# A change to a kernel

A Trainium2 kernel in Tile for eight cores. Each change is traced through the code before it is run; then its result is given, and at the end why.

## The inputs

From the reference program:

~~~python
kernel_name = 'mk_pixart_seq_d1_seqx_r4_846424'
~~~

The reference program's inputs, by name, type and shape, before any split over the cores:

~~~text
x: bfloat16 [32, 256, 256]
cond_1024: bfloat16 [32, 256]
ctx_1024: bfloat16 [32, 256, 256]
L0_xcond_W_mod: bfloat16 [256, 1536]
L0_xcond_b_mod: bfloat16 [1536]
L0_xcond_W_qkv: bfloat16 [256, 768]
L0_xcond_b_qkv: bfloat16 [768]
L0_xcond_W_proj: bfloat16 [256, 256]
L0_xcond_b_proj: bfloat16 [256]
L0_xcond_W_qc: bfloat16 [256, 256]
L0_xcond_b_qc: bfloat16 [256]
L0_xcond_W_kvc: bfloat16 [256, 512]
L0_xcond_b_kvc: bfloat16 [512]
L0_xcond_W_cproj: bfloat16 [256, 256]
L0_xcond_b_cproj: bfloat16 [256]
L0_xcond_W_mlp1: bfloat16 [256, 1024]
L0_xcond_b_mlp1: bfloat16 [1024]
L0_xcond_W_mlp2: bfloat16 [1024, 256]
L0_xcond_b_mlp2: bfloat16 [256]
~~~

## The kernel

This version passes the check below.

~~~python
import numpy as np
from concourse import bass, mybir
from concourse.kernels.custom_comms.mesh import tile_mesh_allgather_device
BF = mybir.dt.bfloat16
F32 = mybir.dt.float32
ACT = mybir.ActivationFunctionType
ALU = mybir.AluOpType
ET = mybir.EngineType
LN_EPS = 1e-6
NB = 4
EXP_SET = "natural_log_exp_and_others"
GELU_SET = "gelu_apprx_tanh_and_others"
P = "L0_xcond_"
def input_shard_spec():
    s = ("core_a", "core_b", "hbm")
    return {"x": (s, None, None), "ctx_1024": (s, None, None), "cond_1024": (s, None)}
class Kern:
    def __init__(self, tc, ins, outs):
        self.tc, self.nc, self.ins, self.out = tc, tc.nc, ins, outs[0]
    def w(self, name):
        return self.ins[P + name]
    def load_w(self, eng, name, cols=None):
        src = self.w(name)
        K, N = src.shape
        k = K // 128
        t = self.const.tile([128, k, N], BF, name="sb_" + name)
        eng.dma_start(out=t[:], in_=src.rearrange("(k p) n -> p k n", p=128))
        return t
    def setup(self):
        nc, tc, ins = self.nc, self.tc, self.ins
        c = self.const
        nc.scalar.preload_act_table_set(EXP_SET)
        self.ident = c.tile([128, 128], BF, name="ident")
        nc.gpsimd.memset(self.ident[:], 1.0)
        nc.gpsimd.affine_select(out=self.ident[:], in_=self.ident[:], pattern=[[-1, 128]], compare_op=ALU.is_equal, fill=0.0,
                                base=0, channel_multiplier=1)
        self.warm = c.tile([128, 512], BF, name="warm")
        nc.vector.memset(self.warm[:], 0.0)
        self.mhalf = c.tile([128, 2], F32, name="mhalf")
        nc.vector.memset(self.mhalf[:], -0.5)
        self.epsc = c.tile([128, 1], F32, name="epsc")
        nc.vector.memset(self.epsc[:], LN_EPS)
        self.ones = c.tile([1, 256], BF, name="ones")
        nc.vector.memset(self.ones[:], 1.0)
        mk = c.tile([128, 4, 2, 16], BF, name="mk_src")
        nc.vector.memset(mk[:], 0.0)
        nc.vector.memset(mk[:, :, 0, :], 1.0)
        self.mk = mk
        x, ctx, wmod = ins["x"], ins["ctx_1024"], self.w("W_mod")
        x0 = c.tile([128, 1, 2, 256], BF, name="x0")
        xr = c.tile([128, NB - 1, 2, 256], BF, name="xr")
        c0 = c.tile([128, 1, 2, 256], BF, name="c0")
        cr = c.tile([128, NB - 1, 2, 256], BF, name="cr")
        self.x = [x0[:, 0]] + [xr[:, b] for b in range(NB - 1)]
        self.ctx = [c0[:, 0]] + [cr[:, b] for b in range(NB - 1)]
        def tok(src, lo, hi):
            return src[lo:hi].rearrange("b (t p) h -> p b t h", p=128)
        nc.sync.dma_start(out=x0[:], in_=tok(x, 0, 1))
        self.cond = c.tile([2 * NB, 128], BF, name="cond")
        nc.scalar.dma_start(out=self.cond[:], in_=ins["cond_1024"].rearrange("b (k c) -> (b k) c", c=128))
        self.Wmod = c.tile([128, 2, 1536], BF, name="Wmod")
        nc.sync.dma_start(out=self.Wmod[:, :, 0:512], in_=wmod[:, 0:512].rearrange("(k p) n -> p k n", p=128))
        self.rowsA = c.tile([16, 128], BF, name="rowsA")
        nc.scalar.dma_start(out=self.rowsA[0:12, :], in_=self.w("b_mod").rearrange("(r c) -> r c", c=128))
        nc.scalar.dma_start(out=self.rowsA[12:14, :], in_=self.w("b_qkv")[0:256].rearrange("(r c) -> r c", c=128))
        nc.sync.dma_start(out=self.rowsA[14:16, :], in_=self.w("b_qc").rearrange("(r c) -> r c", c=128))
        self.Wqkv = self.load_w(nc.sync, "W_qkv")
        self.brow = {}
        def row(eng, n, lo, hi):
            t = c.tile([1, hi - lo], BF, name=f"row_{n}{lo}")
            eng.dma_start(out=t[:], in_=self.w(n)[lo:hi].unsqueeze(0))
            self.brow[n, lo] = t
        nc.sync.dma_start(out=xr[:], in_=tok(x, 1, NB))
        nc.sync.dma_start(out=self.Wmod[:, :, 512:1536], in_=wmod[:, 512:1536].rearrange("(k p) n -> p k n", p=128))
        self.rowsB = c.tile([12, 128], BF, name="rowsB")
        row(nc.sync, "b_mod", 512, 768)
        row(nc.sync, "b_mod", 1280, 1536)
        row(nc.sync, "b_proj", 0, 256)
        nc.sync.dma_start(out=self.rowsB[0:2, :], in_=self.w("b_qkv")[512:768].rearrange("(r c) -> r c", c=128))
        nc.sync.dma_start(out=self.rowsB[2:4, :], in_=self.w("b_kvc")[256:512].rearrange("(r c) -> r c", c=128))
        nc.sync.dma_start(out=self.rowsB[4:12, :], in_=self.w("b_mlp1").rearrange("(r c) -> r c", c=128))
        self.Wproj = self.load_w(nc.sync, "W_proj")
        self.Wqc = self.load_w(nc.sync, "W_qc")
        nc.sync.dma_start(out=c0[:], in_=tok(ctx, 0, 1))
        self.Wkvc = self.load_w(nc.sync, "W_kvc")
        self.Wcproj = self.load_w(nc.sync, "W_cproj")
        row(nc.sync, "b_cproj", 0, 256)
        self.b2 = c.tile([NB, 256], BF, name="b2")
        nc.sync.dma_start(out=self.b2[:], in_=self.w("b_mlp2")[:].partition_broadcast(NB))
        nc.sync.dma_start(out=cr[:], in_=tok(ctx, 1, NB))
        self.W1 = self.load_w(nc.sync, "W_mlp1")
        self.W2 = self.load_w(nc.sync, "W_mlp2")
        self.vx = {}
        for b in range(NB):
            for a in ("s", "c"):
                t = c.tile([128, 2, 16, 17], BF, name=f"vx{a}{b}")
                nc.gpsimd.memset(t[:, :, :, 16:17], 1.0)
                self.vx[a, b] = t
        self.R = c.tile([128, 2 * NB, 2, 2, 8], F32, name="Rall")
    def masks(self):
        nc, c = self.nc, self.const
        prod = c.tile([128, 128], F32, name="mk_prod")
        nc.vector.tensor_tensor(out=prod[:], in0=self.ident[:], in1=self.mk[:].rearrange("p a b c -> p (a b c)"), op=ALU.mult)
        self.mask = c.tile([128, 2], F32, name="mask")
        nc.vector.reduce_sum(out=self.mask[:, 0:1], in_=prod[:], axis=mybir.AxisListType.X)
        nc.vector.tensor_scalar(out=self.mask[:, 1:2], in0=self.mask[:, 0:1], scalar1=-1.0, scalar2=1.0, op0=ALU.mult, op1=ALU.add)
    def warm_up(self, n):
        ps = self.ps.tile([128, 256], F32, name="pw", tag="ot")
        for _ in range(n):
            self.nc.tensor.matmul(ps[:], lhsT=self.warm[:, 0:128], rhs=self.warm[:, 0:256], start=True, stop=True)
    def silu(self):
        nc, c = self.nc, self.const
        ps = self.ps.tile([128, 2, 256], BF, name="psl", tag="ot")
        cT = ps[:, 0, 0:2 * NB]
        nc.tensor.transpose(cT, self.cond[:], self.ident[0:2 * NB, 0:2 * NB])
        nc.tensor.transpose(ps[:, 0, 16:32], self.rowsA[:], self.ident[0:16, 0:16])
        e = c.tile([128, 2 * NB], F32, name="sl_e")
        nc.scalar.activation(out=e[:], in_=cT, func=ACT.Exp, scale=-1.0)
        nc.vector.tensor_scalar(out=e[:], in0=e[:], scalar1=1.0, scalar2=None, op0=ALU.add)
        nc.vector.reciprocal(out=e[:], in_=e[:])
        self.scT = c.tile([128, NB, 2], BF, name="scT")
        nc.vector.tensor_tensor(out=self.scT[:].rearrange("p b k -> p (b k)"), in0=cT, in1=e[:], op=ALU.mult)
        self.bA = c.tile([128, 16], F32, name="bA")
        nc.vector.tensor_copy(out=self.bA[:], in_=ps[:, 0, 16:32])
    def bias_T(self):
        nc, c = self.nc, self.const
        ps = self.ps.tile([128, 2, 256], BF, name="pbT", tag="ot")
        nc.tensor.transpose(ps[:, 0, 0:12], self.rowsB[:], self.ident[0:12, 0:12])
        self.b1 = c.tile([128, 8], F32, name="b1")
        self.bv = c.tile([128, 4], BF, name="bv")
        nc.vector.tensor_copy(out=self.bv[:], in_=ps[:, 0, 0:4])
        nc.vector.tensor_copy(out=self.b1[:], in_=ps[:, 0, 4:12])
    def mod_cols(self, which):
        nc, c = self.nc, self.const
        base = 0 if which == 0 else 768
        ps = self.ps.tile([128, 256], F32, name="pmod", tag="ot")
        for i in range(4):
            for k in range(2):
                nc.tensor.matmul(ps[:, i * NB:(i + 1) * NB], lhsT=self.Wmod[:, k, base + i * 128: base + (i + 1) * 128],
                                 rhs=self.scT[:, :, k], start=k == 0, stop=k == 1)
        t = c.tile([128, 4, NB], F32, name=f"mod{which}")
        o = base // 128
        nc.vector.tensor_tensor(out=t[:], in0=ps[:, 0:4 * NB].rearrange("p (i b) -> p i b", b=NB),
                                in1=self.bA[:, o:o + 4].unsqueeze(2).to_broadcast([128, 4, NB]), op=ALU.add)
        nc.vector.tensor_scalar(out=t[:, 2:4, :], in0=t[:, 2:4, :], scalar1=1.0, scalar2=None, op0=ALU.add)
        self.mod[which] = t
    def rows_to_all(self, src, n, name):
        d = self.tc.dram_tile([n, src.shape[-1]], BF, name="d_" + name)
        self.nc.sync.dma_start(out=d[:], in_=src)
        return d
    def all_row(self, d, r, name):
        t = self.const.tile([128, d.shape[-1]], BF, name=name)
        self.nc.sync.dma_start(out=t[:], in_=d[r].partition_broadcast(128))
        return t
    def row_mm(self, name, n, terms, bias):
        ps = self.ps.tile([n, 256], F32, name=name, tag="ot")
        for i, (l, r) in enumerate(terms):
            self.nc.tensor.matmul(ps[:], lhsT=l, rhs=r, start=i == 0, stop=False)
        self.nc.tensor.matmul(ps[:], lhsT=self.ones[:, 0:n], rhs=bias, start=False, stop=True)
        return ps
    def gate_rows(self):
        nc, c = self.nc, self.const
        self.rows0 = c.tile([NB, 2, 256], BF, name="rows0")
        self.g0f = c.tile([NB, 256], F32, name="g0f")
        ps = self.row_mm("pg", NB, [(self.scT[:, :, k], self.Wmod[:, k, 512:768]) for k in range(2)], self.brow["b_mod", 512][:])
        nc.vector.tensor_copy(out=self.g0f[:], in_=ps[:])
        nc.gpsimd.tensor_copy(out=self.rows0[:, 0, :], in_=self.g0f[:])
    def gate_rows2(self):
        nc, rows = self.nc, self.rows0
        ps = self.row_mm("pbe", NB, [(self.bv[:, k:k + 1].to_broadcast([128, NB]), self.Wproj[:, k, :]) for k in range(2)],
                         self.brow["b_proj", 0][:])
        nc.vector.tensor_tensor(out=rows[:, 1, :], in0=ps[:], in1=self.g0f[:], op=ALU.mult)
        d = self.rows_to_all(rows[:].rearrange("n a c -> n (a c)"), NB, "rows0")
        self.grow = [self.all_row(d, b, f"grow{b}") for b in range(NB)]
    def gate_apply(self, b):
        nc = self.nc
        g = self.grow[b]
        wg = self.wk.tile([128, 2, 256], BF, name="Wpg", tag="Wpg", bufs=2)
        nc.gpsimd.tensor_tensor(out=wg[:], in0=self.Wproj[:], in1=g[:, 0:256].unsqueeze(1).to_broadcast([128, 2, 256]), op=ALU.mult)
        xb = self.wk.tile([128, 2, 256], F32, name="xb", tag="xb", bufs=2)
        nc.gpsimd.tensor_tensor(out=xb[:], in0=self.x[b], in1=g[:, 256:512].unsqueeze(1).to_broadcast([128, 2, 256]), op=ALU.add)
        self.Wpg[b], self.xb[b] = wg, xb
    def cross_rows(self):
        nc, c = self.nc, self.const
        ps = self.row_mm("pbe", 1, [(self.bv[:, 2 + k:3 + k], self.Wcproj[:, k, :]) for k in range(2)], self.brow["b_cproj", 0][:])
        r = c.tile([1, 256], BF, name="rowc")
        nc.vector.tensor_copy(out=r[:], in_=ps[:])
        self.beffc = self.all_row(self.rows_to_all(r[:], 1, "rowc"), 0, "beffc")
    def mlp_rows(self):
        nc, c = self.nc, self.const
        ps = self.row_mm("pg", NB, [(self.scT[:, :, k], self.Wmod[:, k, 1280:1536]) for k in range(2)], self.brow["b_mod", 1280][:])
        rows = c.tile([NB, 2, 256], BF, name="rows1")
        nc.vector.tensor_copy(out=rows[:, 0, :], in_=ps[:])
        nc.gpsimd.tensor_tensor(out=rows[:, 1, :], in0=self.b2[:], in1=rows[:, 0, :], op=ALU.mult)
        d = self.rows_to_all(rows[:].rearrange("n a c -> n (a c)"), NB, "rows1")
        self.mrow = [self.all_row(d, b, f"mrow{b}") for b in range(NB)]
    def ln_stats(self, src, key, ts=(0, 1)):
        nc, wk = self.nc, self.wk
        if 0 in ts:
            self.lnst[key] = tuple(wk.tile([128, 2, n], F32, name="ln", tag=f"ln{n}", bufs=6) for n in (6, 2, 1))
        st, mv, nm = self.lnst[key]
        for t in ts:
            nc.vector.bn_stats(out=st[:, t, :], in_=src[:, t, :])
        for t in ts:
            nc.vector.bn_aggr(out=mv[:, t, :], in_=st[:, t, :])
        if 1 in ts:
            nc.vector.tensor_scalar(out=nm[:, :, 0], in0=mv[:, :, 0], scalar1=-1.0, scalar2=None, op0=ALU.mult)
    def ln_apply(self, src, key, eng=None, rs_eng=None):
        nc, wk = self.nc, self.wk
        _, mv, nm = self.lnst[key]
        rs = wk.tile([128, 2], F32, name="rs", tag="rs", bufs=6)
        if rs_eng is nc.scalar:
            nc.scalar.activation(out=rs[:], in_=mv[:, :, 1], func=ACT.Ln, bias=self.epsc[:])
            nc.scalar.activation(out=rs[:], in_=rs[:], func=ACT.Exp, scale=-0.5)
        else:
            nc.gpsimd.tensor_scalar(out=rs[:], in0=mv[:, :, 1], scalar1=LN_EPS, scalar2=None, op0=ALU.add)
            nc.gpsimd.tensor_tensor(out=rs[:], in0=rs[:], in1=self.mhalf[:], op=ALU.pow)
        xn = wk.tile([128, 2, 256], BF, name="xn", tag="xn", bufs=6)
        eng = eng or nc.gpsimd
        for t in range(2):
            eng.tensor_scalar(out=xn[:, t, :], in0=src[:, t, :], scalar1=nm[:, t, :], scalar2=rs[:, t:t + 1],
                              op0=ALU.add, op1=ALU.mult)
        self.xn[key] = xn
    def transpose_to(self, key, src, name, mod=None, b=None, bufs=3):
        nc = self.nc
        ps = self.ps.tile([128, 2, 256], BF, name="pT", tag="ot")
        for f in range(2):
            for t in range(2):
                nc.tensor.transpose(ps[:, f, t * 128:(t + 1) * 128], src[:, t, f * 128:(f + 1) * 128], self.ident[:])
        o = self.wk.tile([128, 2, 256], BF, name=name, tag=name, bufs=bufs)
        if mod is None:
            nc.vector.tensor_copy(out=o[:], in_=ps[:])
        else:
            m = self.mod[mod]
            for f in range(2):
                nc.vector.tensor_scalar(out=o[:, f, :], in0=ps[:, f, :], scalar1=m[:, 2 + f, b:b + 1], scalar2=m[:, f, b:b + 1],
                                        op0=ALU.mult, op1=ALU.add)
        self.T[key] = o
    def q_proj(self, key, src, W, col0, bcol):
        nc = self.nc
        q = self.q[key] = self.wk.tile([128, 2, 256], BF, name="qT", tag="qT", bufs=3)
        ps = self.ps.tile([128, 2, 256], F32, name="pq", tag="ot")
        for m in range(2):
            for k in range(2):
                nc.tensor.matmul(ps[:, m, :], lhsT=W[:, k, col0 + m * 128:col0 + (m + 1) * 128], rhs=src[:, k, :], start=k == 0, stop=k == 1)
        for m in range(2):
            b = self.bA[:, bcol + m:bcol + m + 1]
            if key == ("s", 0):
                nc.scalar.activation(out=q[:, m, :], in_=ps[:, m, :], func=ACT.Identity, bias=b)
            else:
                nc.vector.tensor_scalar(out=q[:, m, :], in0=ps[:, m, :], scalar1=b, scalar2=None, op0=ALU.add)
    def k_proj(self, key, src, W, col0):
        nc = self.nc
        a = key[0]
        kz = self.kz[key] = self.wk.tile([128, 2, 512], BF, name="kz", tag="kz" + a, bufs=2 if a == "s" else 4)
        ps = self.ps.tile([128, 512], F32, name="pk", tag="ot")
        for m in range(2):
            for k in range(2):
                nc.tensor.matmul(ps[:, m * 256:(m + 1) * 256], lhsT=W[:, k, col0 + m * 128:col0 + (m + 1) * 128], rhs=src[:, k, :],
                                 start=k == 0, stop=k == 1)
        src, eng = ps, nc.vector
        if a == "c":
            src, eng = self.wk.tile([128, 512], BF, name="kraw", tag="kraw", bufs=2), nc.gpsimd
            nc.vector.tensor_copy(out=src[:], in_=ps[:])
        for par in range(2):
            eng.tensor_scalar(out=kz[:, par, :], in0=src[:], scalar1=self.mask[:, par:par + 1], scalar2=None, op0=ALU.mult)
    def v_proj(self, key, src, W, col0):
        nc = self.nc
        ps = self.ps.tile([128, 2, 256], F32, name="pv", tag="ot")
        for t in range(2):
            for k in range(2):
                nc.tensor.matmul(ps[:, t, :], lhsT=src[:, k, t * 128:(t + 1) * 128], rhs=W[:, k, col0:col0 + 256], start=k == 0, stop=k == 1)
        nc.vector.tensor_copy(out=self.vx[key][:, :, :, 0:16], in_=ps[:].rearrange("p t (h d) -> p t h d", d=16))
    def head_id(self, i):
        f, r = divmod(i, 8)
        par, j = divmod(r, 4)
        return f, par, j
    def scores(self, key, i0, widths):
        nc = self.nc
        q, kz = self.q[key], self.kz[key]
        tiles, where, i = [], {}, i0
        for w in widths:
            ps = self.psc.tile([128, w, 512], F32, name="sc", tag="sc")
            tiles.append((ps, i, w))
            for n in range(w):
                where[i] = ps[:, n]
                i += 1
        for kb in range(2):
            for i in where:
                f, par, j = self.head_id(i)
                nc.tensor.matmul(where[i][:, kb * 256:(kb + 1) * 256],
                                 lhsT=kz[32 * j:32 * j + 32, par, f * 256 + kb * 128:f * 256 + kb * 128 + 128],
                                 rhs=q[32 * j:32 * j + 32, f, :], start=True, stop=True)
        for ps, i, w in tiles:
            pt = self.wk.tile([128, w, 512], BF, name="pt", tag="pt", bufs=12)
            nc.scalar.activation(out=pt[:], in_=ps[:], func=ACT.Exp, scale=0.25)
            for n in range(w):
                self.pt[key, i + n] = pt[:, n]
    def av(self, key, f):
        nc = self.nc
        a, b = key
        o = self.ps.tile([128, 2, 8, 17], F32, name="po", tag="ot")
        for i in range(8 * f, 8 * f + 8):
            _, par, j = self.head_id(i)
            hl = 2 * j + par
            pt = self.pt.pop((key, i))
            for t in range(2):
                for kb in range(2):
                    nc.tensor.matmul(o[:, t, hl, :], lhsT=pt[:, kb * 256 + t * 128:kb * 256 + t * 128 + 128],
                                     rhs=self.vx[key][:, kb, f * 8 + hl, :], start=kb == 0, stop=kb == 1)
        r = self.R[:, (0 if a == "s" else NB) + b, f]
        nc.vector.reciprocal(out=r, in_=o[:, :, :, 16])
        if f == 0:
            self.at[key] = self.wk.tile([128, 2, 256], BF, name="at", tag="at", bufs=3)
        nc.vector.tensor_tensor(out=self.at[key][:, :, f * 128:(f + 1) * 128].rearrange("p t (h d) -> p t h d", d=16),
                                in0=o[:, :, :, 0:16], in1=r.unsqueeze(3).to_broadcast([128, 2, 8, 16]), op=ALU.mult)
    def proj(self, key, nm):
        nc = self.nc
        a, b = key
        W = self.Wpg[b] if a == "s" else self.Wcproj
        src = self.T["at" + a, b]
        ps = self.ps.tile([128, 2, 256], F32, name="pp", tag="ot")
        for t in range(2):
            for k in range(2):
                nc.tensor.matmul(ps[:, t, :], lhsT=src[:, k, t * 128:(t + 1) * 128], rhs=W[:, k, :], start=k == 0, stop=k == 1)
        o = self.wk.tile([128, 2, 256], F32, name=nm, tag=nm, bufs=3 if a == "s" else 2)
        (self.x1 if a == "s" else self.x2)[b] = o
        nc.vector.tensor_tensor(out=o[:], in0=ps[:], in1=(self.xb if a == "s" else self.x1p)[b][:], op=ALU.add)
        self.ln_stats(o, (nm, b))
        self.ln_apply(o, (nm, b), nc.vector if key == ("c", NB - 1) else None)
    def resid(self, key, nm):
        a, b = key
        o = (self.x1 if a == "s" else self.x2)[b]
        p = self.wk.tile([128, 2, 256], F32, name=nm + "p", tag=nm + "p", bufs=4)
        add = self.beffc[:] if a == "s" else self.mrow[b][:, 256:512]
        self.nc.gpsimd.tensor_tensor(out=p[:], in0=o[:], in1=add.unsqueeze(1).to_broadcast([128, 2, 256]), op=ALU.add)
        (self.x1p if a == "s" else self.x2p)[b] = p
    def mlp1(self, bs, g):
        nc = self.nc
        n = len(bs)
        w = 4 // n
        if g == 0:
            for b in bs:
                self.h[b] = self.wk.tile([128, 8, 256], BF, name="hT", tag="hT", bufs=3)
        ps = self.psc.tile([128, 2, 512], F32, name="ph", tag="sc")
        pv = ps[:].rearrange("p a b -> p (a b)").rearrange("p (m i c) -> p m i c", m=w, i=n)
        for mi in range(w):
            m = g * w + mi
            for i, b in enumerate(bs):
                for k in range(2):
                    nc.tensor.matmul(pv[:, mi, i, :], lhsT=self.W1[:, k, m * 128:(m + 1) * 128], rhs=self.T["x2", b][:, k, :],
                                     start=k == 0, stop=k == 1)
                nc.scalar.activation(out=self.h[b][:, m, :], in_=pv[:, mi, i, :], func=ACT.Gelu_apprx_tanh, bias=self.b1[:, m:m + 1])
    def mlp2(self, b, t):
        nc = self.nc
        pv = self.ps.tile([128, 256], F32, name="py", tag="ot")
        for k in range(8):
            nc.tensor.matmul(pv[:], lhsT=self.h[b][:, k, t * 128:(t + 1) * 128], rhs=self.W2[:, k, :], start=k == 0, stop=k == 7)
        y = self.wk.tile([128, 256], F32, name="y0", tag="y0", bufs=4)
        nc.vector.tensor_tensor(out=y[:], in0=pv[:], in1=self.mrow[b][:, 0:256], op=ALU.mult)
        nc.vector.tensor_tensor(out=self.y[:, b, t, :], in0=y[:], in1=self.x2p[b][:, t, :], op=ALU.add)
    def run(self):
        tc, nc = self.tc, self.nc
        for n in "mod Wpg xb lnst xn T q kz pt at x1 x1p x2 x2p h".split():
            setattr(self, n, {})
        self.y = self.const.tile([128, NB, 2, 256], BF, name="yout")
        tasks = []
        def T(name, stages, deps, emit, prio, bank="ot"):
            tasks.append(dict(name=name, stages=stages, deps=deps, emit=emit, prio=prio, bank=bank))
        C = 0.512
        order = [("s", 0), ("s", 1), ("s", 2), ("c", 0), ("s", 3), ("c", 1), ("c", 2), ("c", 3)]
        start = {k: i * 16 for i, k in enumerate(order)}
        load = dict(cond=2600, x0=2300, xr=5800, wmod=3500, wqkv=4700, wmodr=7500, rowsB=8800, wproj=8000, wqc=9800, c0=10200,
                    wkvc=10900, wcproj=11400, cr=12600, w1=14200, w2=15700)
        T("mask", [("DVE", 600)], [], self.masks, -40, None)
        T("warm", [("PE", 2900)], [], lambda: self.warm_up(14), -39)
        T("silu", [("PE", 100), ("ACT", 100), ("DVE", 500)], ["cond"], self.silu, -30)
        T("bT", [("PE", 100), ("DVE", 200)], ["rowsB", "HEAD4"], self.bias_T, 0)
        T("mod0", [("PE", 200), ("DVE", 250)], ["silu", "wmod"], lambda: self.mod_cols(0), -28)
        LN, AP = 960, 1900
        gates = {1: "xT0", 2: "HEAD8", 3: "HEAD32"}
        for b in range(NB):
            pr = start["s", b] - 20
            def lnx(b=b):
                self.ln_stats(self.x[b], ("x", b))
                self.ln_apply(self.x[b], ("x", b), *((nc.vector, nc.scalar) if b == 0 else ()))
            T(f"lnx{b}", [("DVE", LN), ("ACT", 290), ("DVE", 520)] if b == 0 else [("DVE", LN), ("POOL", AP)],
              ["x0"] if b == 0 else ["xr", gates[b]], lnx, pr - (12 if b == 0 else 6), None)
            T(f"xT{b}", [("PE", 512 * C), ("DVE", 640)], [f"lnx{b}", "mod0"], lambda b=b: self.transpose_to(("x", b), self.xn["x", b], "xT", 0, b), pr)
            T(f"ks{b}", [("PE", 1024 * C), ("DVE", 1316)], [f"xT{b}", "wqkv"], lambda b=b: self.k_proj(("s", b), self.T["x", b], self.Wqkv, 256), pr)
            T(f"qs{b}", [("PE", 1024 * C), ("ACT", 540) if b == 0 else ("DVE", 784)], [f"xT{b}", "wqkv"],
              lambda b=b: self.q_proj(("s", b), self.T["x", b], self.Wqkv, 0, 12), pr)
            T(f"vs{b}", [("PE", 1024 * C), ("DVE", 600)], [f"xT{b}", "wqkv"], lambda b=b: self.v_proj(("s", b), self.T["x", b], self.Wqkv, 512), pr + 8)
        T("grow0", [("PE", 768 * C), ("DVE", 330)], ["wmodr", "silu", "HEAD4"], self.gate_rows, 1)
        T("grows", [("PE", 768 * C), ("DVE", 340), ("SP", 5000)], ["bT", "wproj", "grow0", "HEAD4"], self.gate_rows2, 1)
        T("crow", [("PE", 768 * C), ("DVE", 330), ("SP", 5000)], ["bT", "wcproj", "HEAD12"], self.cross_rows, 5)
        T("mrow", [("PE", 768 * C), ("DVE", 330), ("SP", 7000)], ["wmodr", "silu", "HEAD36"], self.mlp_rows, 31)
        T("mod1", [("PE", 200), ("DVE", 250)], ["silu", "wmodr", "HEAD40"], lambda: self.mod_cols(1), 50)
        for b in range(NB):
            T(f"g0{b}", [("POOL", 2200)], ["grows", f"HEAD{start['s', b] + 8}"], lambda b=b: self.gate_apply(b), start["s", b] + 2, None)
            pr = start["c", b] - 14
            def lnc(b=b):
                self.ln_stats(self.ctx[b], ("k", b))
                self.ln_apply(self.ctx[b], ("k", b))
            T(f"lnc{b}", [("DVE", LN), ("POOL", AP)], ["c0" if b == 0 else "cr", f"HEAD{max(start['c', b] - 32, 0)}"], lnc, pr - 6, None)
            T(f"cT{b}", [("PE", 512 * C), ("DVE", 600)], [f"lnc{b}"], lambda b=b: self.transpose_to(("k", b), self.xn["k", b], "cT"), pr)
            T(f"kc{b}", [("PE", 1024 * C), ("DVE", 600), ("POOL", 2100)], [f"cT{b}", "wkvc"], lambda b=b: self.k_proj(("c", b), self.T["k", b], self.Wkvc, 0), pr)
            T(f"vc{b}", [("PE", 1024 * C), ("DVE", 600)], [f"cT{b}", "wkvc"], lambda b=b: self.v_proj(("c", b), self.T["k", b], self.Wkvc, 256), pr + 4)
        for a in "sc":
            for b in range(NB):
                last = (a, b) == ("c", NB - 1)
                pr = start[a, b] + (6 if a == "s" else 10)
                if last:
                    pr = 60
                for f in range(2):
                    T(f"av{a}{b}{f}", [("PE", 840), ("DVE", 500)], [f"E{a}{b}{f * 8 + 7}", f"v{a}{b}"], lambda a=a, b=b, f=f: self.av((a, b), f), pr)
                T(f"aT{a}{b}", [("PE", 512 * C), ("DVE", 600)], [f"av{a}{b}0", f"av{a}{b}1"],
                  lambda a=a, b=b: self.transpose_to(("at" + a, b), self.at[a, b], "aT"), pr)
                nm = "x1" if a == "s" else "x2"
                deps = [f"aT{a}{b}"] + ([f"g0{b}"] if a == "s" else [f"x1p{b}", "wcproj"])
                T(f"{nm}p{b}", [("POOL", 1250)], [f"pj{a}{b}", "crow" if a == "s" else "mrow"], lambda a=a, b=b, nm=nm: self.resid((a, b), nm), pr + 5, None)
                T(f"pj{a}{b}", [("PE", 1024 * C), ("DVE", 610), ("DVE", 890)] + ([("POOL", 850), ("DVE", 640)] if last else [("POOL", AP)]),
                  deps, lambda a=a, b=b, nm=nm: self.proj((a, b), nm), pr)
                md = None if a == "s" else 1
                T(f"{nm}T{b}", [("PE", 512 * C), ("DVE", 620)], [f"pj{a}{b}"] + ([] if a == "s" else ["mod1"]),
                  lambda b=b, nm=nm, md=md: self.transpose_to((nm, b), self.xn[nm, b], nm + "T", md, b), pr)
                if a == "s":
                    T(f"qc{b}", [("PE", 1024 * C), ("DVE", 784)], [f"x1T{b}", "wqc"], lambda b=b: self.q_proj(("c", b), self.T["x1", b], self.Wqc, 0, 14), pr)
        groups = [((0, 1), 112), ((2,), 128), ((3,), 128)]
        gate_at = {}
        for bs, at in groups:
            ng = 4 if len(bs) == 2 else 2
            for g in range(ng):
                T(f"m1{bs[0]}_{g}", [("PE", 2048 * C), ("ACT", 4 * 270)], [f"x2T{b}" for b in bs] + [f"HEAD{at}", "w1", "bT"],
                  lambda bs=bs, g=g: self.mlp1(bs, g), 105 + bs[0], "sc")
            for b in bs:
                for t in range(2):
                    T(f"m2{b}{t}", [("PE", 2048 * C), ("DVE", 670)], [f"m1{bs[0]}_{ng - 1}", f"x2p{b}", "w2"], lambda b=b, t=t: self.mlp2(b, t), 108 + b)
            gate_at.setdefault(at, []).append([f"m1{bs[0]}_{g}" for g in range(ng)])
        with tc.manual_schedule(engines={ET.PE, ET.Activation, ET.DVE, ET.Pool}):
            self.setup()
            self.simulate(tasks, order, gate_at, load)
    def simulate(self, tasks, order, gate_at, load):
        nc = self.nc
        heads = [(k, i) for k in order for i in range(16)]
        NH, LAT = len(heads), 170
        fin = dict(load)
        fin["HEAD0"] = 0
        eng = dict(PE=0.0, DVE=700.0, POOL=1800.0, ACT=1400.0, SP=0.0)
        n = 0
        ring = {"ot": [0.0] * 2, "sc": [0.0] * 3}
        pend = sorted(tasks, key=lambda d: d["prio"])
        gelu_mode = False
        self.log = log = []
        def ready(d):
            r = 0.0
            for nm in d["deps"]:
                if nm not in fin:
                    return None
                r = max(r, fin[nm] + LAT)
            if d["bank"]:
                rg = sorted(ring[d["bank"][:2]])
                r = max(r, rg[0] + LAT)
            return r
        while n < NH or pend:
            t = eng["PE"]
            for m in range(n + 1):
                fin.setdefault(f"HEAD{m}", t)
            tr = None
            if n < NH and not (n in gate_at and any(nm not in fin for g in gate_at[n] for nm in g)):
                (a, b), i = heads[n]
                if f"q{a}{b}" in fin and f"k{a}{b}" in fin:
                    tr = max(fin[f"q{a}{b}"], fin[f"k{a}{b}"], sorted(ring["sc"])[1]) + LAT
            if tr is not None and tr <= t + 50:
                if gelu_mode:
                    nc.scalar.preload_act_table_set(EXP_SET)
                    gelu_mode = False
                    eng["ACT"] += 1300
                self.scores((a, b), i, (2, 2))
                t = eng["PE"] = max(t, tr) + 108 + 270 + 108
                log.append((round(t), f"S{a}{b}:{i}"))
                for w in (2, 2):
                    eng["ACT"] = max(eng["ACT"], t + LAT) + 52 + 426 * w
                    r = ring["sc"]
                    r[r.index(min(r))] = eng["ACT"]
                    for _ in range(w):
                        fin[f"E{a}{b}{i}"] = eng["ACT"]
                        i += 1
                        n += 1
                continue
            best, cand = None, []
            for d in pend:
                r = ready(d)
                if r is None:
                    continue
                e0 = d["stages"][0][0] if d["stages"] else None
                if e0 is None or r <= (t if e0 == "PE" else max(t, eng[e0])) + 30:
                    best = d
                    break
                cand.append(r)
            if best is None:
                nxt = [r for r in cand if r > t] + ([tr] if tr is not None else [])
                assert nxt, ("stuck", t, n, [d["name"] for d in pend])
                gap = min(nxt) - t
                if gap > 300 and min(ring["ot"]) <= t and t > 2000:
                    self.warm_up(int(gap // 200))
                eng["PE"] = min(nxt)
                continue
            d = best
            pend.remove(d)
            if not d["stages"]:
                fin[d["name"]] = max(fin[x] for x in d["deps"])
                continue
            if d["name"].startswith("m1") and not gelu_mode:
                nc.scalar.preload_act_table_set(GELU_SET)
                gelu_mode = True
                eng["ACT"] = max(eng["ACT"], t) + 1300
            e = ready(d) - LAT
            d["emit"]()
            hold = None
            for g, c in d["stages"]:
                if g == "ACT" and d["name"].startswith("m1"):
                    e = eng[g] = max(e + LAT, eng[g] + c)
                else:
                    e += LAT
                    e = eng[g] = max(e, eng[g]) + c
                if g != "PE" and hold is None:
                    hold = e
            if d["bank"]:
                r = ring[d["bank"][:2]]
                r[r.index(min(r))] = e if hold is None else hold
            fin[d["name"]] = e
            log.append((round(t), d["name"]))
        self.est = dict(eng)
def kernel(tc, ins, outs):
    nc = tc.nc
    K = Kern(tc, ins, outs)
    with tc.sbuf_pool(name="const", bufs=1) as const, tc.sbuf_pool(name="wk", bufs=2) as wk:
        K.const, K.wk = const, wk
        with tc.psum_pool(name="psc", bufs=3) as psc, tc.psum_pool(name="ps", bufs=2) as ps:
            K.psc, K.ps = psc, ps
            K.run()
        every = const.tile([128, 8, NB * 512], BF, name="every")
        tile_mesh_allgather_device(tc, every[:], K.y[:].rearrange("p b t h -> p (b t h)"), "R p f -> S p R f",
                                   replica_groups=[list(range(8))])
        ov = outs[0].rearrange("(r b) (t p) h -> p r b t h", r=8, p=128)
        for r in range(8):
            nc.sync.dma_start(out=ov[:, r], in_=every[:, r, :].rearrange("p (b t h) -> p b t h", b=NB, t=2))
~~~

## The check

Each version is built for the chip and then run in the instruction-level simulator with its race detector on. The run must end, and the outputs must be finite and agree with the reference within bounds. A version can fail by a data race, a semaphore race, a deadlock, NaN or inf, wrong values, a read of memory that it has not written, or a refusal by the build. The simulator fills memory that was never written with NaN and refuses most reads of bytes that still belong to an earlier tile. Tile gives a tile its slot at its first write; tiles of one tag take their slots in the order in which the code first writes them, while other ready work may be reordered; a deadlock over slots is found when the kernel is built.

## Change 1, to the kernel above

~~~diff
--- before.py
+++ after.py
@@ -14,6 +14,15 @@
 def input_shard_spec():
     s = ("core_a", "core_b", "hbm")
     return {"x": (s, None, None), "ctx_1024": (s, None, None), "cond_1024": (s, None)}
+class Feat:
+    def __init__(self, tile, dma):
+        self.tile, self.dma = tile, dma
+    def all(self, k):
+        return self.tile[:, :, k, :] if self.dma else self.tile[:, k, :]
+    def tok(self, k, t):
+        return self.tile[:, t, k, :] if self.dma else self.tile[:, k, t * 128:(t + 1) * 128]
+    def like(self, ap):
+        return ap.rearrange("p (t c) -> p t c", t=2) if self.dma else ap
 class Kern:
     def __init__(self, tc, ins, outs):
         self.tc, self.nc, self.ins, self.out = tc, tc.nc, ins, outs[0]
@@ -221,28 +230,40 @@
             eng.tensor_scalar(out=xn[:, t, :], in0=src[:, t, :], scalar1=nm[:, t, :], scalar2=rs[:, t:t + 1],
                               op0=ALU.add, op1=ALU.mult)
         self.xn[key] = xn
-    def transpose_to(self, key, src, name, mod=None, b=None, bufs=3):
-        nc = self.nc
-        ps = self.ps.tile([128, 2, 256], BF, name="pT", tag="ot")
-        for f in range(2):
-            for t in range(2):
-                nc.tensor.transpose(ps[:, f, t * 128:(t + 1) * 128], src[:, t, f * 128:(f + 1) * 128], self.ident[:])
-        o = self.wk.tile([128, 2, 256], BF, name=name, tag=name, bufs=bufs)
-        if mod is None:
-            nc.vector.tensor_copy(out=o[:], in_=ps[:])
+    def transpose_to(self, key, src, name, mod=None, b=None, bufs=2, dma=False):
+        nc = self.nc
+        if dma:
+            o = self.wk.tile([128, 2, 2, 128], BF, name=name, tag=name, bufs=bufs)
+            nc.sync.dma_start_transpose(out=o[:].rearrange("p t f c -> p (t f) c"), in_=src[:].rearrange("p t h -> p (t h)"))
+            ft = Feat(o, True)
+            src_of = ft.all
+            if mod is not None:
+                o = self.wk.tile([128, 2, 2, 128], BF, name=name + "m", tag=name + "m", bufs=bufs)
+                ft = Feat(o, True)
         else:
+            ps = self.ps.tile([128, 2, 256], BF, name="pT", tag="ot")
+            for f in range(2):
+                for t in range(2):
+                    nc.tensor.transpose(ps[:, f, t * 128:(t + 1) * 128], src[:, t, f * 128:(f + 1) * 128], self.ident[:])
+            o = self.wk.tile([128, 2, 256], BF, name=name + "e", tag=name + "e", bufs=1)
+            ft = Feat(o, False)
+            src_of = lambda f: ps[:, f, :]
+            if mod is None:
+                nc.vector.tensor_copy(out=o[:], in_=ps[:])
+        if mod is not None:
             m = self.mod[mod]
             for f in range(2):
-                nc.vector.tensor_scalar(out=o[:, f, :], in0=ps[:, f, :], scalar1=m[:, 2 + f, b:b + 1], scalar2=m[:, f, b:b + 1],
+                nc.vector.tensor_scalar(out=ft.all(f), in0=src_of(f), scalar1=m[:, 2 + f, b:b + 1], scalar2=m[:, f, b:b + 1],
                                         op0=ALU.mult, op1=ALU.add)
-        self.T[key] = o
+        self.T[key] = ft
     def q_proj(self, key, src, W, col0, bcol):
         nc = self.nc
         q = self.q[key] = self.wk.tile([128, 2, 256], BF, name="qT", tag="qT", bufs=3)
         ps = self.ps.tile([128, 2, 256], F32, name="pq", tag="ot")
         for m in range(2):
             for k in range(2):
-                nc.tensor.matmul(ps[:, m, :], lhsT=W[:, k, col0 + m * 128:col0 + (m + 1) * 128], rhs=src[:, k, :], start=k == 0, stop=k == 1)
+                nc.tensor.matmul(src.like(ps[:, m, :]), lhsT=W[:, k, col0 + m * 128:col0 + (m + 1) * 128], rhs=src.all(k),
+                                 start=k == 0, stop=k == 1)
         for m in range(2):
             b = self.bA[:, bcol + m:bcol + m + 1]
             if key == ("s", 0):
@@ -256,7 +277,7 @@
         ps = self.ps.tile([128, 512], F32, name="pk", tag="ot")
         for m in range(2):
             for k in range(2):
-                nc.tensor.matmul(ps[:, m * 256:(m + 1) * 256], lhsT=W[:, k, col0 + m * 128:col0 + (m + 1) * 128], rhs=src[:, k, :],
+                nc.tensor.matmul(src.like(ps[:, m * 256:(m + 1) * 256]), lhsT=W[:, k, col0 + m * 128:col0 + (m + 1) * 128], rhs=src.all(k),
                                  start=k == 0, stop=k == 1)
         src, eng = ps, nc.vector
         if a == "c":
@@ -269,7 +290,7 @@
         ps = self.ps.tile([128, 2, 256], F32, name="pv", tag="ot")
         for t in range(2):
             for k in range(2):
-                nc.tensor.matmul(ps[:, t, :], lhsT=src[:, k, t * 128:(t + 1) * 128], rhs=W[:, k, col0:col0 + 256], start=k == 0, stop=k == 1)
+                nc.tensor.matmul(ps[:, t, :], lhsT=src.tok(k, t), rhs=W[:, k, col0:col0 + 256], start=k == 0, stop=k == 1)
         nc.vector.tensor_copy(out=self.vx[key][:, :, :, 0:16], in_=ps[:].rearrange("p t (h d) -> p t h d", d=16))
     def head_id(self, i):
         f, r = divmod(i, 8)
@@ -322,7 +343,7 @@
         ps = self.ps.tile([128, 2, 256], F32, name="pp", tag="ot")
         for t in range(2):
             for k in range(2):
-                nc.tensor.matmul(ps[:, t, :], lhsT=src[:, k, t * 128:(t + 1) * 128], rhs=W[:, k, :], start=k == 0, stop=k == 1)
+                nc.tensor.matmul(ps[:, t, :], lhsT=src.tok(k, t), rhs=W[:, k, :], start=k == 0, stop=k == 1)
         o = self.wk.tile([128, 2, 256], F32, name=nm, tag=nm, bufs=3 if a == "s" else 2)
         (self.x1 if a == "s" else self.x2)[b] = o
         nc.vector.tensor_tensor(out=o[:], in0=ps[:], in1=(self.xb if a == "s" else self.x1p)[b][:], op=ALU.add)
@@ -331,7 +352,7 @@
     def resid(self, key, nm):
         a, b = key
         o = (self.x1 if a == "s" else self.x2)[b]
-        p = self.wk.tile([128, 2, 256], F32, name=nm + "p", tag=nm + "p", bufs=4)
+        p = self.wk.tile([128, 2, 256], F32, name=nm + "p", tag=nm + "p", bufs=2 if a == "s" else 4)
         add = self.beffc[:] if a == "s" else self.mrow[b][:, 256:512]
         self.nc.gpsimd.tensor_tensor(out=p[:], in0=o[:], in1=add.unsqueeze(1).to_broadcast([128, 2, 256]), op=ALU.add)
         (self.x1p if a == "s" else self.x2p)[b] = p
@@ -348,7 +369,8 @@
             m = g * w + mi
             for i, b in enumerate(bs):
                 for k in range(2):
-                    nc.tensor.matmul(pv[:, mi, i, :], lhsT=self.W1[:, k, m * 128:(m + 1) * 128], rhs=self.T["x2", b][:, k, :],
+                    x2 = self.T["x2", b]
+                    nc.tensor.matmul(x2.like(pv[:, mi, i, :]), lhsT=self.W1[:, k, m * 128:(m + 1) * 128], rhs=x2.all(k),
                                      start=k == 0, stop=k == 1)
                 nc.scalar.activation(out=self.h[b][:, m, :], in_=pv[:, mi, i, :], func=ACT.Gelu_apprx_tanh, bias=self.b1[:, m:m + 1])
     def mlp2(self, b, t):
@@ -367,6 +389,11 @@
         tasks = []
         def T(name, stages, deps, emit, prio, bank="ot"):
             tasks.append(dict(name=name, stages=stages, deps=deps, emit=emit, prio=prio, bank=bank))
+        def trans(name, evac, deps, fn, prio, dma):
+            if dma:
+                T(name, [("SP", 1300), (None, 1600)] + ([("DVE", 530)] if evac > 400 else []), deps, lambda: fn(True), prio, None)
+            else:
+                T(name, [("PE", 512 * C), ("DVE", evac)], deps, lambda: fn(False), prio)
         C = 0.512
         order = [("s", 0), ("s", 1), ("s", 2), ("c", 0), ("s", 3), ("c", 1), ("c", 2), ("c", 3)]
         start = {k: i * 16 for i, k in enumerate(order)}
@@ -386,7 +413,7 @@
                 self.ln_apply(self.x[b], ("x", b), *((nc.vector, nc.scalar) if b == 0 else ()))
             T(f"lnx{b}", [("DVE", LN), ("ACT", 290), ("DVE", 520)] if b == 0 else [("DVE", LN), ("POOL", AP)],
               ["x0"] if b == 0 else ["xr", gates[b]], lnx, pr - (12 if b == 0 else 6), None)
-            T(f"xT{b}", [("PE", 512 * C), ("DVE", 640)], [f"lnx{b}", "mod0"], lambda b=b: self.transpose_to(("x", b), self.xn["x", b], "xT", 0, b), pr)
+            trans(f"xT{b}", 640, [f"lnx{b}", "mod0"], lambda dma, b=b: self.transpose_to(("x", b), self.xn["x", b], "xT", 0, b, dma=dma), pr, b > 0)
             T(f"ks{b}", [("PE", 1024 * C), ("DVE", 1316)], [f"xT{b}", "wqkv"], lambda b=b: self.k_proj(("s", b), self.T["x", b], self.Wqkv, 256), pr)
             T(f"qs{b}", [("PE", 1024 * C), ("ACT", 540) if b == 0 else ("DVE", 784)], [f"xT{b}", "wqkv"],
               lambda b=b: self.q_proj(("s", b), self.T["x", b], self.Wqkv, 0, 12), pr)
@@ -403,7 +430,7 @@
                 self.ln_stats(self.ctx[b], ("k", b))
                 self.ln_apply(self.ctx[b], ("k", b))
             T(f"lnc{b}", [("DVE", LN), ("POOL", AP)], ["c0" if b == 0 else "cr", f"HEAD{max(start['c', b] - 32, 0)}"], lnc, pr - 6, None)
-            T(f"cT{b}", [("PE", 512 * C), ("DVE", 600)], [f"lnc{b}"], lambda b=b: self.transpose_to(("k", b), self.xn["k", b], "cT"), pr)
+            trans(f"cT{b}", 331, [f"lnc{b}"], lambda dma, b=b: self.transpose_to(("k", b), self.xn["k", b], "cT", dma=dma), pr, True)
             T(f"kc{b}", [("PE", 1024 * C), ("DVE", 600), ("POOL", 2100)], [f"cT{b}", "wkvc"], lambda b=b: self.k_proj(("c", b), self.T["k", b], self.Wkvc, 0), pr)
             T(f"vc{b}", [("PE", 1024 * C), ("DVE", 600)], [f"cT{b}", "wkvc"], lambda b=b: self.v_proj(("c", b), self.T["k", b], self.Wkvc, 256), pr + 4)
         for a in "sc":
@@ -414,16 +441,17 @@
                     pr = 60
                 for f in range(2):
                     T(f"av{a}{b}{f}", [("PE", 840), ("DVE", 500)], [f"E{a}{b}{f * 8 + 7}", f"v{a}{b}"], lambda a=a, b=b, f=f: self.av((a, b), f), pr)
-                T(f"aT{a}{b}", [("PE", 512 * C), ("DVE", 600)], [f"av{a}{b}0", f"av{a}{b}1"],
-                  lambda a=a, b=b: self.transpose_to(("at" + a, b), self.at[a, b], "aT"), pr)
+                trans(f"aT{a}{b}", 331, [f"av{a}{b}0", f"av{a}{b}1"],
+                      lambda dma, a=a, b=b: self.transpose_to(("at" + a, b), self.at[a, b], "aT", dma=dma), pr, not last)
                 nm = "x1" if a == "s" else "x2"
                 deps = [f"aT{a}{b}"] + ([f"g0{b}"] if a == "s" else [f"x1p{b}", "wcproj"])
                 T(f"{nm}p{b}", [("POOL", 1250)], [f"pj{a}{b}", "crow" if a == "s" else "mrow"], lambda a=a, b=b, nm=nm: self.resid((a, b), nm), pr + 5, None)
                 T(f"pj{a}{b}", [("PE", 1024 * C), ("DVE", 610), ("DVE", 890)] + ([("POOL", 850), ("DVE", 640)] if last else [("POOL", AP)]),
                   deps, lambda a=a, b=b, nm=nm: self.proj((a, b), nm), pr)
                 md = None if a == "s" else 1
-                T(f"{nm}T{b}", [("PE", 512 * C), ("DVE", 620)], [f"pj{a}{b}"] + ([] if a == "s" else ["mod1"]),
-                  lambda b=b, nm=nm, md=md: self.transpose_to((nm, b), self.xn[nm, b], nm + "T", md, b), pr)
+                trans(f"{nm}T{b}", 331 if a == "s" else 640, [f"pj{a}{b}"] + ([] if a == "s" else ["mod1"]),
+                      lambda dma, a=a, b=b, nm=nm, md=md: self.transpose_to((nm, b), self.xn[nm, b], nm + "T", md, b, 2 if a == "s" else 3, dma), pr,
+                      not last)
                 if a == "s":
                     T(f"qc{b}", [("PE", 1024 * C), ("DVE", 784)], [f"x1T{b}", "wqc"], lambda b=b: self.q_proj(("c", b), self.T["x1", b], self.Wqc, 0, 14), pr)
         groups = [((0, 1), 112), ((2,), 128), ((3,), 128)]
@@ -493,8 +521,8 @@
                 r = ready(d)
                 if r is None:
                     continue
-                e0 = d["stages"][0][0] if d["stages"] else None
-                if e0 is None or r <= (t if e0 == "PE" else max(t, eng[e0])) + 30:
+                e0 = d["stages"][0][0]
+                if r <= (t if e0 == "PE" else max(t, eng[e0])) + 30:
                     best = d
                     break
                 cand.append(r)
@@ -508,9 +536,6 @@
                 continue
             d = best
             pend.remove(d)
-            if not d["stages"]:
-                fin[d["name"]] = max(fin[x] for x in d["deps"])
-                continue
             if d["name"].startswith("m1") and not gelu_mode:
                 nc.scalar.preload_act_table_set(GELU_SET)
                 gelu_mode = True
@@ -521,10 +546,12 @@
             for g, c in d["stages"]:
                 if g == "ACT" and d["name"].startswith("m1"):
                     e = eng[g] = max(e + LAT, eng[g] + c)
+                elif g is None:
+                    e += c
                 else:
                     e += LAT
                     e = eng[g] = max(e, eng[g]) + c
-                if g != "PE" and hold is None:
+                if g not in ("PE", None) and hold is None:
                     hold = e
             if d["bank"]:
                 r = ring[d["bank"][:2]]
~~~

### Trace

1. The diff in order.
- `class Feat`: wraps a tile, with the views `all(k)`, `tok(k, t)` and `like(ap)`.
- `transpose_to`: a DMA path writes a `[128, 2, 2, 128]` BF tile from `nc.sync`. Modulation moves to a second tile, tag `name + "m"`. The PE path uses tag `name + "e"` with bufs=1.
- `q_proj`, `k_proj`, `v_proj`, `proj`, `mlp1`: operands go through `Feat`, and some PSUM outputs through `like`.
- `resid`: tag `x1p` goes from 4 buffers to 2; `x2p` stays at 4.
- `trans`: DMA tasks have stages SP, None and perhaps DVE, and no bank.
- Call sites: PE is kept for xT0, aTc3 and x2T3; every other transpose is a DMA.
- `simulate`: the empty-stage branches go and a None stage is added.

2. Layout. Is every element where its reader looks? The source `"p t h -> p (t h)"` has 512 columns, so its 128-column block j is j = 2t + f. The destination `"p t f c -> p (t f) c"` puts block j at index (t f), the same j. Feature 128f + p of token c in token tile t therefore sits at `tile[p, t, f, c]`, given that the call transposes each 128-column block into one middle index; the builder's own code is not printed. `all(1)` is `tile[:, :, 1, :]`, both token tiles of feature block 1. `tok(1, 0)` is `tile[:, 0, 1, :]`. Both match the old `src[:, k, :]` and `src[:, k, t*128:...]`.

3. Matmul shapes. For a DMA tile, `rhs=src.all(k)` is [128, 2, 128], and `like` turns a 256-wide PSUM slice into [128, 2, 128] in the same t-then-c order. In `mlp1`, `pv[:, mi, i, :]` is 256 contiguous columns, so it splits too. Batch 3 uses the PE tile, where `like` returns the slice unchanged. `k_proj` rebinds `src` only after its matmuls. The output columns stay 256 FP32 in one bank, and `start=k == 0` covers the same bytes as before.

4. Legality of the DMA. The Trainium skill's DMA page limits the plain DMA transpose to HWDGE, 2-byte elements, an SBUF destination, partitions in multiples of 16 and 32-byte alignment. Here it is issued on `nc.sync`, in BF, on 128 partitions, with 256-byte blocks. Its sources `xn` and `at` are SBUF tiles in BF. All conditions are met.

5. Can two transpose streams meet? The same page warns of silent corruption between streams, but every transpose here is on SP, which is one stream. The all-gather is the other hazard, through remote writes. Its payload is `K.y`, which needs that core's own x2T tiles, so a core's data leaves after its own transposes. A cycle in which each core transposes while it sends data is then not formed by the payload. Any handshake inside `tile_mesh_allgather_device` is not printed; Tile serializes transposes against remote-DMA sends.

6. Who writes before the read? For xT1 with modulation, the DMA writes `xT`, `src_of = ft.all` is bound to that first `Feat`, and then `ft` is rebound to `xTm`. The two `tensor_scalar` calls read `src_of(f)` and write `ft.all(f)` for f = 0 and 1, covering all four blocks. Without modulation, `self.T` holds the DMA tile itself. On the PE path with modulation, `src_of` is `ps[:, f, :]`. No unwritten block is read.

7. Space. Old transposed tags: five times three tiles of 1 KiB, 15 KiB. New: xT 2, xTm 2, xTe 1, cT 2, aT 2, aTe 1, x1T 2, x2T 3, x2Tm 3, x2Te 1, which is 19 KiB. `x1p` drops two tiles of 2 KiB, 4 KiB. The net is zero.

8. Slots of the transposed tags. xTm is third written at b=3, after HEAD32, and needs ks1, qs1 and vs1, whose priorities are -4, -4 and 4. cT2 needs kc0 and vc0, and lnc2 waits for HEAD64. The aT order is expected as s0, s1, s2, c0, s3, c1, c2; aTs2 needs pjs0 and aTc1 needs pjc0, each a full block of heads earlier. x1T2 needs qc0, which must precede the c0 scores. x2T and x2Tm have three slots for three DMA tiles. SP is outside `manual_schedule`, so it need not follow emission order.

9. Slots of `x1p`. x1p2 takes the slot of x1p0, whose reader is pjc0's DVE add. Starts: s2 = 32, c0 = 48, s3 = 64, c1 = 80. Four heads cost ACT about 2 × (52 + 852) = 1808 ns, so sixteen take about 7.2 us. pjs2 is emitted about 7 us after head 48, and x1p2 is likely just after head 64. pjc0 comes later, about 7 us after head 64. Pool therefore stalls at x1p2 until pjc0's add. Does anything before pjc0 on PE or DVE need Pool work behind x1p2?

10. Candidates. The s3 scores need lnx3, gated at HEAD32 with priority 38, so well before x1p2. The c0 scores need kc0, whose priority of 34 places it before avs2. qc2 needs x1T2, fed by pjs2's `ln_apply`, which precedes x1p2 on Pool. kc2 needs lnc2, ready at HEAD64 and begun on DVE; its emission tends to raise `eng["POOL"]` and so to let x1p2 follow it.

11. The tight one is kc1, whose Pool masking may lie on either side of x1p2. It is needed by the c1 scores at head 80. With E of head 63 at about +2.1 us after head 64, avc01 ends near +3.7, aTc0 near +6.8, and pjc0 is ready near +7.0. The scores of head 80 can start near +8.5. In that gap pjc0 has priority 58, ahead of avs3 at 70 and kc2 at 82, so it should be emitted before the c1 scores. A DVE or SP backlog above about 1.5 us could reverse them, and with kc1 behind x1p2 that would close a cycle. The estimate leans to safety and is not exact.

12. x1p3 takes x1p1's slot, freed by pjc1. It comes about 4 us after head 96. lnc3 is gated at HEAD80 and pjc0's `ln_apply` is emitted earlier still. kc3 is expected near head 96 or soon after, and the c3 scores at head 112 come after pjc1. The pattern repeats.

13. Scheduler code. No task has an empty stage list, so the removed branches were idle. DMA tasks start with "SP", a key in `eng`. The None stage only adds time. `hold` matters only for tasks with a bank, and DMA tasks have none. When no task qualifies, every candidate has r above t, so `nxt` is not empty as long as there is a candidate or `tr` is set.

14. Weighing. Layout, operands, writers and space all close. The riskiest new access is the third write of `x1p` with `bufs=2 if a == "s" else 4`; a slot deadlock at build is the main alternative. It is closed, by estimate only, by pjc0's priority of 58 and the gap before head 80. The forecast is a pass.

Verdict before the run: it passes the check (chance of passing: 66 in 100).

### Result

The version deadlocked.

~~~text
concourse.bass_interp.DeadlockException: Deadlock detected!
Tile x1p_1121 (needed by I-1122, InstTensorTensor from kernel.py::357) is waiting for a slot of tag 'x1p' (without tag= or offset=, a tile's tag is its name) of pool 'wk' (bufs=2); all of that tag's slots are held by x1p_1034, x1p_699.
If the tiles on a line above must be live at the same time, raise bufs= for their tag or give some of them another tag.
Core 0, ins I-1131, InstTensorScalarPtr from kernel.py::287 deadlocked waiting for instruction I-1122, InstTensorTensor from kernel.py::357 to start in instruction I-1131
Core 0, ins I-1132, InstTensorScalarPtr from kernel.py::287 deadlocked waiting for instruction I-1131, InstTensorScalarPtr from kernel.py::287 to start in instruction I-1132
Core 0, ins I-1227, InstTensorTensor from kernel.py::188 deadlocked waiting for instruction I-1132, InstTensorScalarPtr from kernel.py::287 to start in instruction I-1227
Core 0, ins I-1229, InstTensorTensor from kernel.py::190 deadlocked waiting for instruction I-1227, InstTensorTensor from kernel.py::188 to start in instruction I-1229
Core 0, ins I-1301, InstTensorScalarPtr from kernel.py::225 deadlocked waiting for instruction I-1229, InstTensorTensor from kernel.py::190 to start in instruction I-1301
Core 0, ins I-1302, InstTensorTensor from kernel.py::226 deadlocked waiting for instruction I-1301, InstTensorScalarPtr from kernel.py::225 to complete in instruction I-1302
Core 0, ins I-1304, InstTensorScalarPtr from kernel.py::230 deadlocked waiting for instruction I-1302, InstTensorTensor from kernel.py::226 to complete in instruction I-1304
Core 0, ins I-1305, InstTensorScalarPtr from kernel.py::230 deadlocked waiting for instruction I-1302, InstTensorTensor from kernel.py::226 to complete in instruction I-1305
Core 0, ins I-1305, InstTensorScalarPtr from kernel.py::230 deadlocked waiting for instruction I-1304, InstTensorScalarPtr from kernel.py::230 to start in instruction I-1305
[cut]
~~~

## Trying a fix

Steps 9, 11 and 14 name this access: x1p_1121 is the third write of `x1p`, both slots are held by x1p_1034 and x1p_699, and Pool masks I-1131 and I-1132 wait behind I-1122 (likely `kc1`; the chain is cut). Four slots remove the wait; raw transpose tiles can pay.

~~~diff
--- before.py
+++ after.py
@@ -234,5 +234,5 @@
         nc = self.nc
         if dma:
-            o = self.wk.tile([128, 2, 2, 128], BF, name=name, tag=name, bufs=bufs)
+            o = self.wk.tile([128, 2, 2, 128], BF, name=name, tag=name if mod is None else "Traw", bufs=bufs if mod is None else 1)
             nc.sync.dma_start_transpose(out=o[:].rearrange("p t f c -> p (t f) c"), in_=src[:].rearrange("p t h -> p (t h)"))
             ft = Feat(o, True)
@@ -353,5 +353,5 @@
         a, b = key
         o = (self.x1 if a == "s" else self.x2)[b]
-        p = self.wk.tile([128, 2, 256], F32, name=nm + "p", tag=nm + "p", bufs=2 if a == "s" else 4)
+        p = self.wk.tile([128, 2, 256], F32, name=nm + "p", tag=nm + "p", bufs=4)
         add = self.beffc[:] if a == "s" else self.mrow[b][:, 256:512]
         self.nc.gpsimd.tensor_tensor(out=p[:], in0=o[:], in1=add.unsqueeze(1).to_broadcast([128, 2, 256]), op=ALU.add)
~~~

Four batches never wait for an `x1p` slot. The two extra tiles cost 4 KiB; raw `xT` and `x2T` shrink from five 1 KiB tiles to one, so space is unchanged. Each raw tile's only readers are the two `tensor_scalar` calls emitted in the same call, before the next raw DMA, so that slot adds no cycle. A hidden wait on `aT`, `cT` or `xTm`, now two deep, is the remaining risk, but their readers should precede the third writes. Chance of passing: 84 in 100.

The patched version passed the check.

The pass confirms that four `x1p` slots remove the stall and that the tiles fit; it does not show which batch's masks stood behind it, so `kc1` stays a guess. No chip ran it. The patch cures the fault by taking back the `x1p` cut, and gives up overlap between a raw transpose and the previous modulation. "A hidden wait on `aT`, `cT` or `xTm`, now two deep" leaves out `x1T`, also two deep and ordered by priorities alone.

## Why change 1 failed

The deciding rule comes from the code and the message: `manual_schedule` fixes Pool's order as `simulate` emits it, and `ready` models only PSUM's `ring`, none of the slots of `wk`. Nothing held back the emission of the third `x1p` until the first tile's last reader had been emitted. The wait becomes a deadlock when that reader in turn needs work that stands behind the write on Pool; the printed lines show the queue behind I-1122, and the link back to the reader is in the part that is cut. Before the change, four slots for four batches meant that no write of that tag had to wait.

On a chip. The build stops while the instructions are being ordered, so no program exists and nothing reaches a chip.

The trace in hindsight. Step 9 named the right tile, slot, reader and Pool stall, and step 11 named the way in which it could become a cycle. Step 11's false step is "The estimate leans to safety": its margin of about 1.5 us holds only without backlog, and it put no figure on the backlog.

`simulate` tests heads before any task, so priority 58 protects `pjc0` against tasks and not against heads. `aTc0` shares `eng["SP"]` with the other DMA transposes, each costing 1300, so one queued ahead uses most of the margin. A wait for DVE or for `ring["ot"]` can use the rest.

What should have been seen is that no dependency ties batch 2's `x1p` to `pjc0`. Step 14 turned an estimate into a closure with "It is closed, by estimate only". Step 12 repeated the estimate for batch 3. The patched version relies on neither, because each batch has its own `x1p` slot, and its single raw slot is safe because the readers are emitted in the same `transpose_to` call as the write.

To carry over. When a tag's `bufs` is cut under a fixed per-engine order, check that the slot's last reader never needs work that stands behind the tile that reuses the slot. An explicit dependency, or one call that emits the write and its readers together, can ensure it by emitting that reader first. A timing estimate from a scheduler that does not model those slots does not close the question.
